# A change to a kernel

A Trainium2 kernel in raw Bass. Each change is traced through the code before it is run; then its result is given, and at the end why.

## The inputs

From the reference program:

~~~python
kernel_name = 'mk_adaln_ffn_d1_seqx_r8_26a2a9'
~~~

The reference program's inputs, by name, type and shape:

~~~text
x: float32 [32, 32, 256]
itok_B_0_7: int32 [32]
L0_cond_Wg: float32 [256, 1024]
L0_cond_Wu: float32 [256, 1024]
L0_cond_Wd: float32 [1024, 256]
L0_cond_Ag: float32 [8, 256, 16]
L0_cond_Bg: float32 [8, 16, 1024]
L0_cond_Au: float32 [8, 256, 16]
L0_cond_Bu: float32 [8, 16, 1024]
L0_cond_Ad: float32 [8, 1024, 16]
L0_cond_Bd: float32 [8, 16, 256]
L0_ffn_ln_w: float32 [256]
L0_ffn_ff_ln_w: float32 [256]
L0_ffn_wq: float32 [256, 2048]
L0_ffn_wk: float32 [256, 512]
L0_ffn_wv: float32 [256, 512]
L0_ffn_wo: float32 [2048, 256]
L0_ffn_wg: float32 [256, 16]
L0_ffn_w1: float32 [16, 256, 256]
L0_ffn_w3: float32 [16, 256, 256]
L0_ffn_w2: float32 [16, 256, 256]
~~~

## The kernel

This version passes the check below. Parts that the changes do not touch are left out, as marked.

~~~python
from contextlib import ExitStack
import numpy as np
import concourse.bass as bass
from concourse import mybir
ALU = mybir.AluOpType
ACT = mybir.ActivationFunctionType
F32 = mybir.dt.float32
F32R = mybir.dt.float32r
BF16 = mybir.dt.bfloat16
I32 = mybir.dt.int32
U32 = mybir.dt.uint32
AX = mybir.AxisListType
P = 128
SEQ = 32
D = 256
KD = D // P
T = 1024
NT = T // P
SPT = P // SEQ
GROUP = 512
NG = T // GROUP
TPG = GROUP // P
# ... lines 23 to 28 left out
HEADS, KVH, HD = 32, 8, 64
QPK = HEADS // KVH
KVP = KVH // 2
HALF = KVH * SPT // 2
QKC = (HEADS + KVH) * HD // GROUP
NE, TOPK = 16, 4
EPS = 1e-5
SCALE = 1.0 / 8.0
WG, WU, BG, BU, WD, AD, MCOLS = 0, 256, 512, 640, 768, 1024, 1152
# ... lines 38 to 49 left out
HXR, XSR, YR, NACC = 4, 8, 6, 3
ROWS_DVE = NT - 2
TOP, INDEX, FLOATS, HIT, SEL, COUNT = 1, 2, 3, 4, 5, 6
W13, W13_LO, WCOLS, W2COLS = 0, KD * 2 * D, KD * 4 * D, KD * D
# ... lines 54 to 56 left out
def build(nc, x, seq_adapter, cond_head, cond_w, qkv_w, wo_w, gate_w, expert_w, norms, consts, ff_row, route_tab, out):
    with ExitStack() as ctx:
        cursor = [nc.sbuf_base + 31 & ~31]
        def sb(name, shape, dt=F32):
            size = mybir.dt.size(dt) * int(np.prod(shape[1:]))
            t = nc.alloc_sbuf_tensor_at(name, shape, dt, offset=cursor[0])
            cursor[0] += size + 31 & ~31
            assert cursor[0] <= nc.sbuf_usable_end, (name, cursor[0], nc.sbuf_usable_end)
            return t
        def pair(name, shape):
            return sb(name + "_hi", shape, F32R), sb(name + "_lo", shape, F32R)
        def sem(name):
            return ctx.enter_context(nc.semaphore(name))
        def ps(name, shape):
            return ctx.enter_context(nc.psum_tensor(name, shape, F32))
        resid = sb("resid", [P, NT, D])
        ident = sb("ident", [P, P])
# ... lines 74 to 84 left out
        rstd1 = sb("rstd1", [P, NT])
# ... lines 86 to 99 left out
        xa_parts = [pair("xa0", [P, 2, GROUP]), None]
        xa = sb("xa", [P, 2, GROUP])
        xT[1] = pair("xT1", [P, KD, GROUP])
        xa_parts[1] = pair("xa1", [P, 2, GROUP])
        da_hi, da_lo = pair("da", [P, GROUP])
        silu_g = sb("silu_g", [P, 2, GROUP])
        act = sb("act", [P, 2, GROUP])
# ... lines 107 to 120 stand in the diff
        top8 = sb("top8", [P, NT, 8])
# ... lines 122 to 129 stand in the diff
        sel = sb("sel", [P, NT, NE], BF16)
# ... lines 131 to 136 stand in the diff
        v_blk = sb("v_blk", [P, 2, KVH, SPT, HD], F32R)
        probs_at = cursor[0]
        pT_hi, pT_lo = pair("pT", [P, KVH, P])
        shared = probs_end = cursor[0]
        cursor[0] = probs_at
        o_rows = sb("o_rows", [P, SPT, KVP, P])
        assert cursor[0] == shared
        qc = sb("qc", [P, 2, GROUP])
        qs = sb("qs", [P, 2, GROUP])
        qr = sb("qr", [P, QKC, GROUP])
        shared = cursor[0]
# ... lines 148 to 159 stand in the diff
        acc_rows = [nc.alloc_sbuf_tensor_at(f"acc_rows{i}", [P, NT, D], F32, offset=qkv_at + 4 * i * NT * D) for i in range(NACC)]
        cursor[0] = qkv_at + 4 * NE * WCOLS
        msilu = sb("msilu", [P, D])
        mact = sb("mact", [P, 2, D])
        mactT = sb("mactT", [P, KD * P])
        cursor[0] = probs_end
# ... lines 166 to 171 stand in the diff
        ends = sb("ends", [1, NE])
        full = sb("full", [1, NE, CAP - 1])
# ... lines 174 to 186 left out
        ringA = ps("ringA", [P, 2, GROUP])
        ringT = ps("ringT", [P, 2, GROUP])
        wide = ps("wide", [P, 4, GROUP])
# ... lines 190 to 201 left out
        xT_full, xT_hi_done, xT_lo_done = sem("xT_full"), sem("xT_hi_done"), sem("xT_lo_done")
        xa_full, xa_masked = sem("xa_full"), sem("xa_masked")
# ... lines 204 to 210 stand in the diff
        c_full = sem("c_full")
        meansq1_done, shifted1_done, rstd1_done = sem("meansq1_done"), sem("shifted1_done"), sem("rstd1_done")
# ... lines 213 to 217 left out
        qk_full, qk_read, qk_roped = sem("qk_full"), sem("qk_read"), sem("qk_roped")
        kT_zero, blocks_zero, v_spread = sem("kT_zero"), sem("blocks_zero"), sem("v_spread")
# ... lines 220 to 222 left out
        prob_done, zsum_done, zinv_done = sem("prob_done"), sem("zsum_done"), sem("zinv_done")
        pT_full, pT_hi_done, pT_lo_done = sem("pT_full"), sem("pT_hi_done"), sem("pT_lo_done")
        o_full, o_normed = sem("o_full"), sem("o_normed")
        oT_full, oT_hi_done, oT_lo_done = sem("oT_full"), sem("oT_hi_done"), sem("oT_lo_done")
# ... lines 227 to 229 left out
        route_ready, fill_ready, fill_out, ffw_in, tab_in = (sem(n) for n in ("route_ready", "fill_ready", "fill_out", "ffw_in", "tab_in"))
        acc_set, id_set = sem("acc_set"), sem("id_set")
        FILLS, ACC_SETS = 9, NACC + 1
# ... lines 233 to 239 left out
        hx_out = [sem(f"hx_out{i}") for i in range(HXR)]
# ... lines 241 to 269 left out
        def wait(eng, semaphore, value):
            if isinstance(value, int) and value <= 0:
                return
            eng.wait_ge(semaphore, value)
# ... lines 274 to 279 left out
        def attn_bank(t):
            return wide[:, 3, D:2 * D] if isinstance(t, int) and t == 0 else ringT[:, 1, D:2 * D]
# ... lines 282 to 286 left out
        down_bank = [wide[:, i, 0:D] for i in range(2)]
        xs_bank = [wide[:, 2 + i, 0:KD * P] for i in range(2)]
        act_bank = [ringA[:, i, 0:KD * P] for i in range(2)]
        def turned(c, part, qT):
            if c > 0:
                return [(qT[:, c - 1, :, :].rearrange("p s (g q) -> p g s q", g=QPK),
                         ringT[:, c % 2, :].rearrange("p (g s q) -> p g s q", g=QPK, s=SPT))]
# ... lines 294 to 301 stand in the diff
        block = ctx.enter_context(nc.Block())
        @block.sync
        def _(sp):
            def raw(n, src, cols):
                wait(sp, lo_done, n - 1)
# ... lines 307 to 396 left out
        def _(pool):
# ... lines 398 to 411 left out
            def split(n):
# ... lines 413 to 416 left out
                pool.tensor_tensor(**lo_part(lo, staging[:, n % 2, 0:hi.shape[-1]], hi)).then_inc(lo_done, 1)
# ... lines 418 to 425 left out
            def row_scales(g):
# ... lines 427 to 430 left out
                pool.tensor_tensor(rstd1[:, cols], shifted1[:, cols],
                                   cst[:, C_EXP:C_EXP + 1].broadcast_to([P, TPG]), ALU.pow).then_inc(rstd1_done, 1)
            pool.wait_ge(powers_set, 2)
            row_scales(0)
# ... lines 435 to 441 stand in the diff
                wait(pool, qkT_full, QKC * t)
                cos = qc[:, c % 2, :].rearrange("p (h f d) -> p h f d", f=2, d=HD // 2)
                sin = qs[:, c % 2, :].rearrange("p (h f d) -> p h f d", f=2, d=HD // 2)
                rot = qr[:, c, :].rearrange("p (h f d) -> p h f d", f=2, d=HD // 2)
                for f in range(2):
                    last = pool.tensor_tensor(rot[:, :, f, :], cos[:, :, f, :], sin[:, :, 1 - f, :], ALU.add)
                last.then_inc(qk_roped, 1)
            def shift(t, half):
                pool.wait_ge(zmax_done, 2 * t + half + 1)
# ... lines 451 to 453 left out
            def moe_rows(t):
                if t == 0:
                    pool.wait_ge(ffw_in, 16)
                if t >= HXR:
                    pool.wait_ge(hx_out[t % HXR], 16 * TOPK * (t // HXR))
# ... lines 459 to 472 left out
            def scatter(m, k):
                if k == 0:
                    pool.wait_ge(slot_done, m + 1)
                    pool.wait_ge(id_set, m + 1)
                    if m < ROWS_DVE:
                        pool.wait_ge(h2_ready, m + 1)
                    else:
                        pool.wait_ge(last_rows, m - ROWS_DVE + 1)
                    pool.wait_ge(gates_done, m + 1)
                    if m == 0:
                        pool.wait_ge(fill_out, 16 * FILLS)
                pool.indirect_dma_start(out=rows_dram, out_offset=bass.IndirectOffsetOnAxis(slot[:, m, k:k + 1], 0),
                                        in_=hx[:, m % HXR, :], in_offset=None, bounds_check=SLOTS + P - 1
                                        ).then_inc(hx_out[m % HXR], 16)
# ... lines 487 to 526 left out
            def gates(m):
                pool.wait_ge(ginv_done, m + 1)
                pool.tensor_tensor(hx[:, m % HXR, WT:WT + NE], picked[:, m, :], ginv[:, m:m + 1].broadcast_to([P, NE]),
                                   ALU.mult).then_inc(gates_done, 1)
            def send(m):
                gates(m)
                for k in range(TOPK):
                    scatter(m, k)
# ... lines 535 to 540 left out
            pool.tensor_tensor(wg_f[:, :, :], staging[:, n % 2, 0:KD * NE].rearrange("p (k n) -> p k n", k=KD),
                               cst[:, C_FF:C_FF + KD].unsqueeze(2).broadcast_to([P, KD, NE]), ALU.mult).then_inc(wg_scaled, 1)
# ... lines 543 to 546 left out
            pool.tensor_tensor(**lo_part(wg_lo[:, :, :], wg_f[:, :, :], wg_hi[:, :, :])).then_inc(lo_done, 1)
            attend(1, moe=False)
            attend(2)
            for t in range(3, NT - 2):
                attend(t)
# ... lines 552 to 561 stand in the diff
            send(t - 2)
            pick(t - 1)
            send(t - 1)
            moe_rows(t)
            pick(t)
            send(t)
            pool.wait_ge(acc_set, 16 * ACC_SETS)
            for b in range(NBLK):
                pool.wait_ge(y_done, b + 1)
                wait(pool, y_out[b % NACC], 16 * (b // NACC))
# ... lines 572 to 576 left out
        def _(act_e):
            def copy(out, in_, scale=None):
                if scale is None:
                    return act_e.activation(out, in_, ACT.Copy)
                return act_e.activation(out, in_, ACT.Copy, scale=scale)
# ... lines 582 to 590 left out
            def hidden(s):
                act_e.wait_ge(pair_full, s + 1)
                wait(act_e, act_done, s - 1)
                act_e.activation(silu_g[:, s % 2, :], gu[s % 2][0], ACT.Silu).then_inc(silu_done, 1)
                act_e.wait_ge(act_done, s + 1)
                wait(act_e, act_used, s - 1)
                copy(act_hi[:, s % 2, :], act[:, s % 2, :]).then_inc(act_hi_done, 1)
            def rows_out(g):
                act_e.wait_ge(c_full, g + 1)
                for i in range(TPG):
                    rows = wide[:, i // 2, (i % 2) * D:(i % 2 + 1) * D]
                    copy(resid[:, g * TPG + i, :], rows)
                    wait(act_e, meansq1_done, g * TPG + i)
                    act_e.activation(xa[:, 1, 0:D], rows, ACT.Square, scale=D ** -0.5,
                                     accum_out=meansq1[:, g * TPG + i:g * TPG + i + 1]).then_inc(meansq1_done, 1)
            def kl_hi(moe, attn):
                if moe is not None:
                    wait(act_e, logit_full, moe)
                    copy(h2T_hi[:, :, :].rearrange("p k n -> p (k n)"), kl_bank(moe)[:, 0:KD * P]).then_inc(h2T_hi_done, 1)
                if attn is not None:
                    for k in range(KD):
                        last = copy(hT_hi[:, k, :], attn_bank(attn)[:, k * P:(k + 1) * P],
                                    cst[:, C_LN + k:C_LN + k + 1])
# ... lines 614 to 620 stand in the diff
                act_e.wait_ge(x1_done, t + 1)
                act_e.wait_ge(meansq1_done, NT) if isinstance(t, int) and t == 0 else wait(act_e, meansq2_done, t)
                act_e.activation(squares[:, :], resid[:, t, :], ACT.Square, scale=D ** -0.5,
                                 accum_out=meansq2[:, t:t + 1]).then_inc(meansq2_done, 1)
            def turned_hi(t, chunks_):
                for c in chunks_:
                    act_e.wait_ge(qkT_full, QKC * t + c + 1)
                    for dst, src in turned(c, 0, qT_hi):
                        last = copy(dst, src)
# ... lines 630 to 636 stand in the diff
                    zv = z[:, half * 2:half * 2 + 2, :, :].rearrange("p a n k -> p (a n k)")
                    act_e.activation(zv, zv, ACT.Exp).then_inc(prob_done, 1)
            def probs_hi(t, j):
                act_e.wait_ge(pT_full, 2 * t + j + 1)
# ... lines 641 to 646 stand in the diff
            def gate_sum(m):
                act_e.wait_ge(picked_done, m + 1)
                act_e.activation(picked[:, m, :], picked[:, m, :], ACT.Copy, accum_out=gsum[:, m:m + 1]).then_inc(gsum_done, 1)
            def attend(t, before=True, moe=True, rows=True):
                if moe:
                    residual_square(t - 2)
                if before:
                    for a in range(1, KVP):
                        outputs_hi(t - 1, a)
                exponentials(t)
                for j in range(2):
# ... lines 658 to 664 stand in the diff
                if rows or moe:
                    act_e.wait_ge(kl_full, t + 3)
                    kl_hi(t - 2 if moe else None, t + 2 if rows else None)
                outputs_hi(t, 0)
# ... lines 669 to 702 left out
            def expert_hi(i):
                e = ORDER[i]
                act_e.wait_ge(ew_in[load_sem(i)], 32 if i < 4 else 64)
                copy(ew[:, e, W13:W13_LO], ew_raw[e][:, :]).then_inc(ew_hi_done, 1)
# ... lines 707 to 714 left out
            act_e.wait_ge(kl_full, NT + 2)
            kl_hi(t - 2, None)
# ... lines 717 to 739 stand in the diff
                act_e.wait_ge(xsT_full, b + 1)
                wait(act_e, m_full, b - 1)
                copy(xsT_hi[:, b % 2, :], xs_bank[b % 2]).then_inc(xsT_hi_done, 1)
            def silu(b):
                act_e.wait_ge(m_full, b + 1)
                wait(act_e, m_act, b)
                act_e.activation(msilu[:, :], gu_bank[b % 2][:, 0:D], ACT.Silu).then_inc(m_silu, 1)
            def scaled(b):
# ... lines 748 to 755 left out
                copy(y[:, b % YR, :], down_bank[b % 2], g).then_inc(y_done, 1)
            rows_hi(0)
            for b in range(NBLK + 3):
                if b + 1 < NBLK:
                    rows_hi(b + 1)
                if b >= 3:
# ... lines 762 to 769 stand in the diff
        def _(dve):
            def first_split(n):
                _src, hi, lo = chunks[n]
                dve.wait_ge(raw_in[n], 16)
                dve.wait_ge(hi_in[n], 16)
                dve.tensor_tensor(**lo_part(lo, staging[:, n, 0:hi.shape[-1]], hi)).then_inc(lo_done, 1)
# ... lines 776 to 781 stand in the diff
            dve.wait_ge(ids_in, 16)
            dve.wait_ge(mask_step, 1)
# ... lines 784 to 795 left out
            def masked(dst, g, src):
                picked = amask[:, g * TPG * SPT:(g + 1) * TPG * SPT].unsqueeze(2).broadcast_to([P, TPG * SPT, SEQ])
# ... lines 798 to 816 left out
            def kl_lo(moe, attn):
# ... lines 818 to 820 left out
                if attn is not None:
                    for k in range(KD):
                        last = dve.scalar_tensor_tensor(
# ... lines 824 to 827 left out
            def rope_products(t, c):
                dve.wait_ge(qk_full, QKC * t + c + 1)
                wait(dve, qk_roped, QKC * t + c - 1)
                heads = GROUP // HD
                src = ringA[:, c % 2, :].rearrange("p (h d) -> p h d", d=HD)
                for dst, col in ((qc, C_COS), (qs, C_SIN)):
                    table = cst[:, col:col + HD].unsqueeze(1).broadcast_to([P, heads, HD])
                    last = dve.tensor_tensor(dst[:, c % 2, :].rearrange("p (h d) -> p h d", d=HD), src, table, ALU.mult)
                last.then_inc(qk_read, 1)
# ... lines 837 to 839 left out
            def v_low(t):
                dve.wait_ge(v_hi_done, t + 1)
                dve.tensor_tensor(**lo_part(v[:, 1, :], ringA[:, 1, :], v[:, 0, :])).then_inc(v_lo_done, 1)
            def turned_low(t, c):
                dve.wait_ge(qkT_hi_done, QKC * t + c + 1)
                for (hi, src), (lo, _src) in zip(turned(c, 0, qT_hi), turned(c, 1, qT_lo)):
                    last = dve.tensor_tensor(**lo_part(lo, src, hi))
                last.then_inc(qkT_lo_done, 1)
# ... lines 848 to 877 left out
            v_low(0)
            for c in range(3, QKC):
                turned_low(0, c - 3)
                rope_products(0, c)
            for c in range(2, QKC):
                turned_low(0, c)
# ... lines 884 to 890 stand in the diff
                half = slice(j * 4, (j + 1) * 4)
                dve.tensor_tensor(**lo_part(pT_lo[:, half, :].rearrange("p a n -> p (a n)"), ringT[:, j, :],
# ... lines 893 to 899 stand in the diff
                for part, more in ((0, mask), (1, zv)):
                    if part:
                        dve.wait_ge(z_masked, 4 * t + (2 * half + 1))
                    src = wide[:, pairs, part * 2 * P:(part + 1) * 2 * P]
                    dve.scalar_tensor_tensor(out=zv, in0=src, scalar=SCALE, in1=more,
                                             op0=ALU.mult, op1=ALU.add).then_inc(z_masked, 1)
                dve.wait_ge(z_masked, 4 * t + (2 * half + 2))
                dve.tensor_reduce(zmax[:, half * HALF:(half + 1) * HALF], z[:, pairs, :, :].rearrange("p a n k -> p (a n) k"),
                                  AX.X, ALU.max).then_inc(zmax_done, 1)
            def sums(t):
                dve.wait_ge(prob_done, 2 * t + 2)
                dve.tensor_reduce(zsum[:, :], z[:, :, :, :].rearrange("p a n k -> p (a n) k"), AX.X, ALU.add).then_inc(zsum_done, 1)
                dve.wait_ge(zsum_done, t + 1)
                dve.reciprocal(zinv[:, :, :, :].rearrange("p a j s -> p (a j s)"), zsum[:, :]).then_inc(zinv_done, 1)
            def norm(t, pairs):
                dve.wait_ge(o_full, t + 1)
                dve.wait_ge(zinv_done, t + 1)
                for a in pairs:
                    inv = zinv[:, a, :, :].unsqueeze(3).broadcast_to([P, 2, SPT, HD])
                    dve.tensor_tensor(o_rows[:, :, a, :].rearrange("p s (j d) -> p j s d", j=2),
                                      wide[:, a, :].rearrange("p (j s d) -> p j s d", j=2, s=SPT), inv, ALU.mult).then_inc(o_normed, 1)
            def last_moe_rows(m):
                if m == ROWS_DVE:
                    dve.wait_ge(ffw_in, 16)
                dve.wait_ge(hx_out[m % HXR], 16 * TOPK * (m // HXR))
                dve.wait_ge(x1_done, m + 1)
                dve.wait_ge(rstd2_done, m + 1)
                dve.scalar_tensor_tensor(out=hx[:, m % HXR, 0:D], in0=resid[:, m, :], scalar=rstd2[:, m:m + 1], in1=ffw[:, :],
                                         op0=ALU.mult, op1=ALU.mult).then_inc(last_rows, 1)
# ... lines 929 to 958 left out
            def gate_scale(m):
                dve.wait_ge(gsum_done, m + 1)
                dve.reciprocal(ginv[:, m:m + 1], gsum[:, m:m + 1]).then_inc(ginv_done, 1)
            def attend(t, before=True, moe=True, rows=True):
# ... lines 963 to 971 left out
                if before:
                    outputs_low(t - 1, 2)
                    outputs_low(t - 1, 3)
                if t >= 4:
                    gate_scale(t - 4)
                rope_products(t + 1, 1)
                probs_low(t, 0)
                probs_low(t, 1)
# ... lines 980 to 992 stand in the diff
                turned_low(t + 1, 4)
                if rows or moe:
                    rows_low(t - 2 if moe else None, t + 2 if rows else None)
                outputs_low(t, 0)
                if before:
# ... lines 998 to 1008 left out
            def expert_lo(i):
                e = ORDER[i]
                dve.wait_ge(ew_hi_done, i + 1)
                dve.tensor_tensor(**lo_part(ew[:, e, W13_LO:WCOLS], ew_raw[e][:, :], ew[:, e, W13:W13_LO])).then_inc(ew_lo_done, 1)
# ... lines 1013 to 1025 stand in the diff
            place(t - 3)
            slots(t - 3)
            sums(t)
            gate_scale(t - 3)
            norm(t, range(KVP))
            read_logits(t - 2)
# ... lines 1032 to 1048 stand in the diff
            slots(t - 1)
# ... lines 1050 to 1063 stand in the diff
            def act_turned(b):
                dve.wait_ge(mT_full, b + 1)
                wait(dve, d_full, b)
                dve.tensor_copy(mactT[:, :], act_bank[b % 2]).then_inc(mT_done, 1)
            def gated(b):
                dve.wait_ge(m_silu, b + 1)
                wait(dve, mT_full, b - 1)
                dve.tensor_tensor(mact[:, b % 2, :], msilu[:, :], gu_bank[b % 2][:, D:2 * D], ALU.mult).then_inc(m_act, 1)
            def block_table():
# ... lines 1073 to 1079 left out
                dve.tensor_tensor(earlier[:, :, :], tab[:, R_TRI:R_BLK].rearrange("o (e f) -> o e f", f=NE),
                                  more[:, :].unsqueeze(1).broadcast_to([1, NE, NE]), ALU.mult).then_inc(tab_step, 1)
# ... lines 1082 to 1085 left out
                dve.tensor_tensor(over[:, :, :], tab[:, R_BLK:R_OFF].unsqueeze(2).broadcast_to([1, NDYN, NE]),
                                  end_blk[:, :].unsqueeze(1).broadcast_to([1, NDYN, NE]), ALU.is_ge).then_inc(tab_step, 1)
# ... lines 1088 to 1094 left out
                dve.tensor_reduce(row_sum[:, :], passed[:, :, :], AX.X, ALU.add).then_inc(tab_step, 1)
                dve.wait_ge(tab_step, 9)
# ... lines 1097 to 1112 stand in the diff
                for h in range(NT // 2):
                    tiles = slice(2 * h, 2 * h + 2)
                    rows = acc_rows[b % NACC][:, tiles, :]
                    dve.wait_ge(acc_in[i * NT // 2 + h], 16)
                    wait(dve, acc_summed, (i - 1) * NT // 2 + h + 1)
                    if b < NBLK - 1:
                        dve.tensor_tensor(resid[:, tiles, :], resid[:, tiles, :], rows, ALU.add).then_inc(acc_summed, 1)
                    else:
                        dve.tensor_tensor(rows, rows, resid[:, tiles, :], ALU.add).then_inc(out_rows, 1)
        @block.tensor
        def _(pe):
            def product(out, st, mv, first, last):
                terms = ((st[0], mv[0]), (st[0], mv[1]), (st[1], mv[0]))
                for i, (a, b) in enumerate(terms):
                    mm = pe.matmul(out, a, b, start=first and i == 0, stop=last and i == 2, skip_group_check=True)
                return mm
            def turn_x(g, k):
# ... lines 1130 to 1132 left out
                for i in range(TPG):
                    mm = pe.transpose(xT_bank(g, k)[:, i * P:(i + 1) * P], x_rows[:, i, k * P:(k + 1) * P], ident[:, :])
                mm.then_inc(xT_full, 1)
            def x_adapters(g, i):
# ... lines 1137 to 1139 left out
                for k in range(KD):
                    pe.wait_ge(xT_lo_done, KD * g + k + 1)
                    c = (AG, AU)[i] + k * P
                    mm = product(xa_bank(g, i), (head_hi[:, c:c + P], head_lo[:, c:c + P]),
                                 (xT[g][0][:, k, :], xT[g][1][:, k, :]), k == 0, k == KD - 1)
                mm.then_inc(xa_full, 1)
            def gate_up(s):
# ... lines 1147 to 1157 left out
                for i, c in enumerate((BG, BU)):
                    pe.wait_ge(xa_lo_done, 2 * g + i + 1)
                    mm = product(gu[m % 2][i], (cw_hi[:, m, c:c + P], cw_lo[:, m, c:c + P]),
                                 (xa_parts[g][0][:, i, :], xa_parts[g][1][:, i, :]), False, True)
                mm.then_inc(pair_full, 1)
            def down(s):
                g, m, h = s // MH, s % MH, s % 2
                pe.wait_ge(act_lo_done, s + 1)
                if m == 0:
                    wait(pe, meansq1_done, TPG * g)
# ... lines 1168 to 1171 left out
                mm = product(wide[:, 2, :], (cw_hi[:, m, AD:AD + P], cw_lo[:, m, AD:AD + P]),
                             (act_hi[:, h, :], act_lo[:, h, :]), m == 0, m == MH - 1)
                mm.then_inc(act_used, 1)
            def down_b(g):
                pe.wait_ge(da_lo_done, g + 1)
                for i in range(TPG):
                    tok = slice(i * P, (i + 1) * P)
                    mm = product(wide[:, i // 2, (i % 2) * D:(i % 2 + 1) * D], (da_hi[:, tok], da_lo[:, tok]),
                                 (head_hi[:, BD:BD + D], head_lo[:, BD:BD + D]), False, i % 2 == 1)
                mm.then_inc(c_full, 1)
            def rows_turned(moe, attn):
                if moe is not None:
                    pe.wait_ge(x1_done, moe + 1)
                    for k in range(KD):
                        mm = pe.transpose(kl_bank(moe)[:, k * P:(k + 1) * P], resid[:, moe, k * P:(k + 1) * P], ident[:, :])
# ... lines 1187 to 1193 stand in the diff
                    pe.wait_ge(lo_done, FIRST_QKV + c + 1)
                if c == 0:
                    pe.wait_ge(hT_lo_done, t + 1)
                    wait(pe, x1_done, t - 2)
                elif c == 1:
                    wait(pe, v_lo_done, t)
                    wait(pe, logit_read, t - 3)
                    wait(pe, placed_done, t - 4)
                elif isinstance(t, int) and t == 0 and c in (3, QKC):
                    pe.wait_ge(*((v_lo_done, 1) if c == 3 else (qk_read, 2)))
                else:
                    pe.wait_ge(qk_read, QKC * t + c - 1)
                for k in range(KD):
                    mm = product(ringA[:, c % 2, :], (hT_hi[:, k, :], hT_lo[:, k, :]),
                                 (qkvw_hi[:, c, k, :], qkvw_lo[:, c, k, :]), k == 0, k == KD - 1)
                mm.then_inc(qk_full if c < QKC else v_full, 1)
            def turn_qk(t, c):
                pe.wait_ge(qk_roped, QKC * t + c + 1)
                if isinstance(t, int) and t == 0 and c == 0:
                    pe.wait_ge(act_done, MH * NG)
# ... lines 1214 to 1217 left out
                for n in range(GROUP // P):
                    mm = pe.transpose(ringT[:, c % 2, n * P:(n + 1) * P], qr[:, c, n * P:(n + 1) * P], ident[:, :])
                mm.then_inc(qkT_full, 1)
            def scores(t, half):
# ... lines 1222 to 1224 left out
                for a in range(2 * half, 2 * half + 2):
                    pe.wait_ge(qkT_lo_done, QKC * t + a + 2)
                    bank = wide[:, a, :].rearrange("p (x s k) -> p x s k", x=4, s=SPT)
                    for s in range(SPT):
                        k_ = kT_blk[:, a, s, :, :, :].rearrange("p x j k -> p (x j k)")
                        for i, qT in enumerate((qT_hi, qT_lo)):
                            mm = pe.matmul(bank[:, :, s, :], qT[:, a, s, :], k_, start=i == 0, stop=i == 1, skip_group_check=True)
                mm.then_inc(s_full, 1)
            def turn_p(t, j, before):
# ... lines 1234 to 1240 left out
                for a in range(KVP):
                    n = j * 4 + a
                    rows = z[:, n // 2, (n % 2) * SPT:(n % 2 + 1) * SPT, :].rearrange("p s k -> p (s k)")
                    mm = pe.transpose(ringT[:, j, a * P:(a + 1) * P], rows, ident[:, :])
                mm.then_inc(pT_full, 1)
            def heads_out(t):
                pe.wait_ge(v_lo_done, t + 1)
                pe.wait_ge(v_spread, 16 * SPT * (t + 1))
                for h in range(KVH):
# ... lines 1250 to 1252 left out
                    mm = product(wide[:, h // 2, (h % 2) * D:(h % 2 + 1) * D], (pT_hi[:, h, :], pT_lo[:, h, :]), v_, True, True)
                mm.then_inc(o_full, 1)
            def turn_o(t, a):
                pe.wait_ge(o_normed, KVP * t + a + 1)
                if a < 2 and isinstance(t, int) and t == NT - 1:
                    pe.wait_ge(*((pT_lo_done, 2 * NT) if a == 0 else (h2T_lo_done, NT - 2)))
                elif a == 0:
                    pe.wait_ge(qkT_lo_done, QKC * (t + 2))
                elif a == 1:
                    if not isinstance(t, int) or t + 2 < NT:
                        pe.wait_ge(hT_lo_done, t + 3)
                    if isinstance(t, int):
                        wait(pe, h2T_lo_done, t - 1)
                else:
                    pe.wait_ge(oT_lo_done, KVP * t + a - 1)
                for s in range(SPT):
                    mm = pe.transpose(ringT[:, a % 2, s * P:(s + 1) * P], o_rows[:, s, a, :], ident[:, :])
                mm.then_inc(oT_full, 1)
            def attention_out(t, part, attn=True):
                if part == 0:
                    pe.wait_ge(oT_lo_done, KVP * (t + 1))
                    if isinstance(t, int) and t == 0:
                        pe.wait_ge(lo_done, FIRST_WO + OCHUNKS)
                    if attn:
                        pe.wait_ge(qk_read, QKC * (t + 3))
# ... lines 1278 to 1290 stand in the diff
                gate_up(s)
                if s == MH + 1:
# ... lines 1293 to 1318 left out
            def bank_read(logits_of, ranks_of):
                wait(pe, logit_read, logits_of)
                wait(pe, placed_done, ranks_of)
            def logits(m):
                pe.wait_ge(h2T_lo_done, m + 1)
                pe.wait_ge(v_lo_done, min(m + 4, NT))
                for k in range(KD):
                    mm = product(logit_bank, (h2T_hi[:, k, :], h2T_lo[:, k, :]),
                                 (wg_hi[:, k, :], wg_lo[:, k, :]), k == 0, k == KD - 1)
                mm.then_inc(logit_full, 1)
            def ranks(m):
                if m == 0:
                    pe.wait_ge(route_ready, 4)
                pe.wait_ge(hit_step, COUNT * m + SEL)
# ... lines 1333 to 1338 stand in the diff
                    turn_o(t - 1, 1)
                scores(t, 1)
                project(t + 1, 0)
                if before:
                    turn_o(t - 1, 2)
                    turn_o(t - 1, 3)
# ... lines 1345 to 1350 left out
                if before:
# ... lines 1352 to 1356 left out
                    for c in range(2, QKC):
                        attention_out(t - 1, c - 1)
                        turn_qk(t + 1, c)
                    attention_out(t - 1, QKC - 1)
                    attention_out(t - 1, QKC)
                else:
# ... lines 1363 to 1372 stand in the diff
                if before:
                    attention_out(t - 1, QKC + 1)
                turn_o(t, 0)
                if before:
                    attention_out(t - 1, QKC + 2)
# ... lines 1378 to 1403 left out
            attention_out(t - 1, 2, False)
            attention_out(t - 1, 3, False)
            bank_read(t - 2, t - 2)
# ... lines 1407 to 1416 stand in the diff
                attention_out(t, part, False)
                if part == 0:
                    rows_turned(t - 1, None)
                if part == 3:
# ... lines 1421 to 1431 left out
            pe.matmul(ends_bank, all_ones[:, :], before_[:, NT, :], start=True, stop=True, skip_group_check=True).then_inc(ends_full, 1)
            def rows_in_turned(b):
                pe.wait_ge(xs_in[b % XSR], 16 * (b // XSR + 1))
                wait(pe, xsT_lo_done, b - 1)
                for k in range(KD):
                    mm = pe.transpose(xs_bank[b % 2][:, k * P:(k + 1) * P], xs[:, b % XSR, k * P:(k + 1) * P], ident[:, :])
                mm.then_inc(xsT_full, 1)
            def gate_up_e(b, e):
# ... lines 1440 to 1442 left out
                for k in range(KD):
# ... lines 1444 to 1446 left out
                    mm = product(gu_bank[b % 2], (xsT_hi[:, b % 2, tok], xsT_lo[:, b % 2, tok]), w, k == 0, k == KD - 1)
                mm.then_inc(m_full, 1)
            def act_turn(b):
                pe.wait_ge(m_act, b + 1)
                wait(pe, mT_done, b - 1)
                for k in range(KD):
                    mm = pe.transpose(act_bank[b % 2][:, k * P:(k + 1) * P], mact[:, b % 2, k * P:(k + 1) * P], ident[:, :])
                mm.then_inc(mT_full, 1)
            def down_e(b, e):
                pe.wait_ge(mT_done, b + 1)
                wait(pe, y_done, b - 1)
                for k in range(KD):
                    w = ew2[:, bass.ds(e, 1), k * D:(k + 1) * D].rearrange("p o n -> p (o n)")
                    mm = pe.matmul(down_bank[b % 2], mactT[:, k * P:(k + 1) * P], w, start=k == 0, stop=k == KD - 1)
# ... lines 1461 to 1470 left out
            def keep_clock(n):
                for _ in range(n):
                    pe.matmul(gu_bank[1], ident[:, :], resid[:, 0:2, :].rearrange("p t d -> p (t d)"), start=True, stop=True,
                              skip_group_check=True)
# ... lines 1475 to 1492 left out
def lay_out(inputs):
# ... lines 1494 to 1513 left out
    half = HD // 2
# ... lines 1515 to 1537 left out
~~~

## The check

Each version is built for the chip and then run in the instruction-level simulator with its race detector on. The run must end, and the outputs must be finite and agree with the reference within bounds. A version can fail by a data race, a semaphore race, a deadlock, NaN or inf, wrong values, a read of memory that it has not written, or a refusal by the build. The simulator fills memory that was never written with NaN and refuses most reads of bytes that still belong to an earlier tile.

## Change 1, to the kernel above

~~~diff
--- before.py
+++ after.py
@@ -107,14 +107,14 @@
         act_hi, act_lo = pair("actp", [P, 2, GROUP])
         fill = sb("fill", [P, ROW])
         cursor[0] = overlay
-        hrow = sb("hrow", [P, 2, D])
+        hrow = sb("hrow", [P, 1, D])
+        squares = sb("squares", [P, D])
         hT_hi, hT_lo = pair("hT", [P, KD, P])
         wo_hi, wo_lo = pair("wo", [P, KVP * QPK, D])
         hole = cursor[0]
         h2T_hi, h2T_lo = pair("h2T", [P, KD, P])
         hx = sb("hx", [P, HXR, ROW])
         ffw = sb("ffw", [P, D])
-        squares = sb("squares", [P, D])
         below_diag = sb("below_diag", [P, P], BF16)
         all_ones = sb("all_ones", [P, P], BF16)
         logit = sb("logit", [P, NT, NE])
@@ -122,8 +122,6 @@
         topi = sb("topi", [P, NT, 8], U32)
         topf = sb("topf", [P, NT, TOPK])
         negmax = sb("negmax", [P, NT])
-        ex = sb("ex", [P, NT, NE])
-        picked = sb("picked", [P, NT, NE])
         gsum = sb("gsum", [P, NT])
         ginv = sb("ginv", [P, NT])
         hit = sb("hit", [P, NT, TOPK, NE])
@@ -131,6 +129,7 @@
         before_ = sb("before_", [P, NT + 1, NE], BF16)
         placed = sb("placed", [P, TOPK, NE])
         slot = sb("slot", [P, NT, TOPK], I32)
+        v = sb("v", [P, 2, GROUP], F32R)
         assert cursor[0] <= hole + 4 * KD * T * 2, cursor[0] - hole
         cursor[0] = hole + 4 * KD * T * 2
         kT_blk = sb("kT_blk", [P, KVP, SPT, 2, 2, SEQ], F32R)
@@ -148,12 +147,12 @@
         qT_hi, qT_lo = pair("qT", [P, KVP, SPT, P])
         after = cursor[0]
         z = sb("z", [P, KVP, 2 * SPT, SEQ])
-        cursor[0] = after
-        v = sb("v", [P, 2, GROUP], F32R)
         zmax = sb("zmax", [P, KVH * SPT])
         zsum = sb("zsum", [P, KVH * SPT])
         zinv = sb("zinv", [P, KVP, 2, SPT])
         oT_hi, oT_lo = pair("oT", [P, KVP * QPK, P])
+        ex = sb("ex", [P, NT, NE])
+        picked = sb("picked", [P, NT, NE])
         end_of_attention = cursor[0]
         ew = nc.alloc_sbuf_tensor_at("ew", [P, NE, WCOLS], F32R, offset=qkv_at)
         ew_raw = [nc.alloc_sbuf_tensor_at(f"ew_raw{e}", [P, W13_LO], F32, offset=qkv_at + 4 * (e * WCOLS + W13_LO)) for e in range(NE)]
@@ -166,6 +165,8 @@
         ew2 = sb("ew2", [P, NE, W2COLS])
         xs = nc.alloc_sbuf_tensor_at("xs", [P, XSR, ROW], F32, offset=staging_at)
         assert XSR * ROW <= 2 * MCOLS
+        last_oT = [nc.alloc_sbuf_tensor_at(f"last_oT{i}", [P, QPK, P], F32R, offset=cursor[0] - 4 * W2COLS * (NE - 10) + 4 * QPK * P * i)
+                   for i in range(2)]
         y = sb("y", [P, YR, D])
         xsT_hi, xsT_lo = pair("xsT", [P, 2, KD * P])
         tab = sb("tab", [1, RCOLS])
@@ -204,7 +205,7 @@
         xa_hi_done, xa_lo_done = sem("xa_hi_done"), sem("xa_lo_done")
         da_masked, da_hi_done, da_lo_done = sem("da_masked"), sem("da_hi_done"), sem("da_lo_done")
         silu_done = sem("silu_done")
-        act_done = sem("act_done")
+        act_done, act_zero = sem("act_done"), sem("act_zero")
         act_hi_done = sem("act_hi_done")
         act_lo_done = sem("act_lo_done")
         act_used = sem("act_used")
@@ -294,8 +295,12 @@
             bank = ringT[:, 0, :].rearrange("p (a s k) -> p a s k", a=KVP, s=SPT)
             rows = [slice(j * HD, (j + 1) * HD) for j in range(2)]
             return [(kT_blk[row, :, :, part, j, :], bank[row, :, :, :]) for j, row in enumerate(rows)]
-        def o_turned(a, oT):
-            return (oT[:, a * QPK:(a + 1) * QPK, :].rearrange("p g (s q) -> p g s q", s=SPT),
+        def oT_heads(t, a, part):
+            if isinstance(t, int) and t == NT - 1 and a == KVP - 1:
+                return last_oT[part][:, :, :]
+            return (oT_hi, oT_lo)[part][:, a * QPK:(a + 1) * QPK, :]
+        def o_turned(t, a, part):
+            return (oT_heads(t, a, part).rearrange("p g (s q) -> p g s q", s=SPT),
                     ringT[:, a % 2, :].rearrange("p (s g q) -> p g s q", s=SPT, g=QPK))
         def lo_part(lo, full, hi):
             return dict(out=lo, in0=full, in1=hi.bitcast(F32), op=ALU.subtract)
@@ -435,7 +440,7 @@
             pool.wait_ge(rstd1_done, 1)
             def attention_rows(t):
                 wait(pool, kl_full, t)
-                pool.tensor_tensor(hrow[:, 1, :], resid[:, t, :], rstd1[:, bass.ds(t, 1)].broadcast_to([P, D]),
+                pool.tensor_tensor(hrow[:, 0, :], resid[:, t, :], rstd1[:, bass.ds(t, 1)].broadcast_to([P, D]),
                                    ALU.mult).then_inc(h_ready, 1)
             def rope_add(t, c):
                 pool.wait_ge(qk_read, QKC * t + c + 1)
@@ -552,10 +557,12 @@
             attend(NT - 2, rows=False)
             t = NT - 1
             moe_rows(t - 2)
+            gates(t - 4)
             for half in range(2):
                 shift(t, half)
+                for k in range(2):
+                    scatter(t - 4, 2 * half + k)
             pick(t - 3)
-            send(t - 4)
             send(t - 3)
             pick(t - 2)
             moe_rows(t - 1)
@@ -614,7 +621,6 @@
                     last.then_inc(hT_hi_done, 1)
             def v_part(t):
                 act_e.wait_ge(v_full, t + 1)
-                wait(act_e, zsum_done, t)
                 wait(act_e, v_spread, 16 * SPT * t)
                 copy(v[:, 0, :], ringA[:, 1, :]).then_inc(v_hi_done, 1)
             def residual_square(t):
@@ -630,7 +636,7 @@
                     last.then_inc(qkT_hi_done, 1)
             def outputs_hi(t, a):
                 act_e.wait_ge(oT_full, KVP * t + a + 1)
-                copy(*o_turned(a, oT_hi)).then_inc(oT_hi_done, 1)
+                copy(*o_turned(t, a, 0)).then_inc(oT_hi_done, 1)
             def exponentials(t):
                 for half in range(2):
                     act_e.wait_ge(z_shifted, 2 * t + half + 1)
@@ -641,6 +647,9 @@
                 copy(pT_hi[:, j * 4:(j + 1) * 4, :].rearrange("p a n -> p (a n)"), ringT[:, j, :]).then_inc(pT_hi_done, 1)
             def gates_exp(m):
                 act_e.wait_ge(hit_step, COUNT * m + TOP)
+                if m == 0:
+                    act_e.wait_ge(fill_out, 16 * FILLS)
+                    act_e.wait_ge(acc_set, 16 * ACC_SETS)
                 copy(negmax[:, m:m + 1], top8[:, m, 0:1], -1.0).then_inc(negmax_done, 1)
                 act_e.wait_ge(negmax_done, m + 1)
                 act_e.activation(ex[:, m, :], logit[:, m, :], ACT.Exp, bias=negmax[:, m:m + 1]).then_inc(exp_done, 1)
@@ -658,7 +667,7 @@
                     probs_hi(t, j)
                 if t >= 3:
                     gates_exp(t - 3)
-                first_turned = 1 if before else 3
+                first_turned = 1 if before else 2
                 turned_hi(t + 1, range(first_turned))
                 v_part(t + 1)
                 turned_hi(t + 1, range(first_turned, QKC))
@@ -717,23 +726,24 @@
             gate_sum(t - 3)
             for i in range(2):
                 expert_hi(i)
-            for a in range(KVP):
+            for a in range(2):
                 outputs_hi(t, a)
             gates_exp(t - 2)
+            for a in range(2, KVP):
+                outputs_hi(t, a)
             residual_square(t - 1)
             gate_sum(t - 2)
-            expert_hi(2)
             act_e.wait_ge(kl_full, NT + 3)
             kl_hi(t - 1, None)
+            expert_hi(2)
             gates_exp(t - 1)
-            for i in range(3, 5):
-                expert_hi(i)
             gate_sum(t - 1)
             residual_square(t)
             act_e.wait_ge(kl_full, NT + 4)
             kl_hi(t, None)
             gates_exp(t)
             gate_sum(t)
+            act_e.activation(ex[:, 0, 0:1], ex[:, 0, 0:1], ACT.Silu)
             act_e.wait_ge(ends_full, 1)
             copy(ends[:, :], ends_bank[0:1, :]).then_inc(ends_done, 1)
             def rows_hi(b):
@@ -762,8 +772,8 @@
                     if b - 3 == NE:
                         act_e.wait_ge(tab_done, 2)
                     scaled(b - 3)
-                if b + 5 < NE:
-                    expert_hi(b + 5)
+                if b + 3 < NE:
+                    expert_hi(b + 3)
                 if b < NBLK:
                     silu(b)
         @block.vector
@@ -776,6 +786,7 @@
             def x_low(g, k):
                 dve.wait_ge(xT_hi_done, KD * g + k + 1)
                 dve.tensor_tensor(**lo_part(xT[g][1][:, k, :], xT_bank(g, k), xT[g][0][:, k, :])).then_inc(xT_lo_done, 1)
+            dve.memset(act[:, 0, :], 0.0).then_inc(act_zero, 1)
             x_low(0, 0)
             first_split(0)
             x_low(0, 1)
@@ -884,7 +895,7 @@
             rows_low(None, 1)
             def outputs_low(t, a):
                 dve.wait_ge(oT_hi_done, KVP * t + a + 1)
-                dve.tensor_tensor(**lo_part(o_turned(a, oT_lo)[0], o_turned(a, oT_hi)[1], o_turned(a, oT_hi)[0])
+                dve.tensor_tensor(**lo_part(o_turned(t, a, 1)[0], o_turned(t, a, 0)[1], o_turned(t, a, 0)[0])
                                   ).then_inc(oT_lo_done, 1)
             def probs_low(t, j):
                 dve.wait_ge(pT_hi_done, 2 * t + j + 1)
@@ -893,7 +904,6 @@
                                             pT_hi[:, half, :].rearrange("p a n -> p (a n)"))).then_inc(pT_lo_done, 1)
             def mask_scores(t, half):
                 dve.wait_ge(s_full, 2 * t + half + 1)
-                dve.wait_ge(v_spread, 16 * SPT * (t + 1))
                 pairs = slice(half * 2, half * 2 + 2)
                 mask = cst[:, C_MASK:C_MASK + 2 * P].unsqueeze(1).broadcast_to([P, 2, 2 * P])
                 zv = z[:, pairs, :, :].rearrange("p a n k -> p a (n k)")
@@ -980,13 +990,22 @@
                 rope_products(t + 1, 2)
                 rope_products(t + 1, 3)
                 sums(t)
-                rope_products(t + 1, 4)
-                turned_low(t + 1, 0)
-                norm(t, (0,))
-                turned_low(t + 1, 1)
-                norm(t, (1,))
-                turned_low(t + 1, 2)
-                v_low(t + 1)
+                if before:
+                    rope_products(t + 1, 4)
+                    turned_low(t + 1, 0)
+                    norm(t, (0,))
+                    turned_low(t + 1, 1)
+                    norm(t, (1,))
+                    turned_low(t + 1, 2)
+                    v_low(t + 1)
+                else:
+                    turned_low(t + 1, 0)
+                    rope_products(t + 1, 4)
+                    turned_low(t + 1, 1)
+                    norm(t, (0,))
+                    v_low(t + 1)
+                    turned_low(t + 1, 2)
+                    norm(t, (1,))
                 norm(t, (2,))
                 turned_low(t + 1, 3)
                 norm(t, (3,))
@@ -1013,13 +1032,13 @@
             dve.wait_ge(eidx_f_done, 1)
             t = NT - 1
             slots(t - 4)
+            gate_scale(t - 4)
             hits(t - 3)
             mask_scores(t, 0)
             outputs_low(t - 1, 1)
             mask_scores(t, 1)
             outputs_low(t - 1, 2)
             outputs_low(t - 1, 3)
-            gate_scale(t - 4)
             for j in range(2):
                 probs_low(t, j)
             rows_low(t - 2, None)
@@ -1032,17 +1051,16 @@
             outputs_low(t, 0)
             outputs_low(t, 1)
             hits(t - 2)
+            expert_lo(0)
             outputs_low(t, 2)
+            outputs_low(t, 3)
             residual(t - 1)
-            outputs_low(t, 3)
-            last_moe_rows(t - 1)
             place(t - 2)
             slots(t - 2)
             gate_scale(t - 2)
-            for i in range(2):
-                expert_lo(i)
             rows_low(t - 1, None)
-            expert_lo(2)
+            last_moe_rows(t - 1)
+            expert_lo(1)
             read_logits(t - 1)
             hits(t - 1)
             place(t - 1)
@@ -1050,14 +1068,12 @@
             gate_scale(t - 1)
             residual(t)
             rows_low(t, None)
-            last_moe_rows(t)
             read_logits(t)
             hits(t)
+            last_moe_rows(t)
             place(t)
             slots(t)
             gate_scale(t)
-            for i in range(3, 5):
-                expert_lo(i)
             def rows_lo(b):
                 dve.wait_ge(xsT_hi_done, b + 1)
                 dve.tensor_tensor(**lo_part(xsT_lo[:, b % 2, :], xs_bank[b % 2], xsT_hi[:, b % 2, :])).then_inc(xsT_lo_done, 1)
@@ -1097,16 +1113,16 @@
                 dve.tensor_tensor(row_sum[:, :], row_sum[:, :], tab[:, R_OFF:RCOLS], ALU.add).then_inc(tab_step, 1)
                 dve.wait_ge(tab_step, 10)
                 dve.tensor_scalar(blk_rows[:, :], row_sum[:, :], float(SLOTS), None, ALU.min).then_inc(tab_done, 1)
-            dve.wait_ge(hx_out[t % HXR], 16 * TOPK * NT // HXR)
             block_table()
+            expert_lo(2)
             rows_lo(0)
             for b in range(NBLK + 2):
                 if b + 1 < NBLK:
                     rows_lo(b + 1)
                 if b >= 2:
                     act_turned(b - 2)
-                if b + 5 < NE:
-                    expert_lo(b + 5)
+                if b + 3 < NE:
+                    expert_lo(b + 3)
                 if b < NBLK:
                     gated(b)
             for i, b in enumerate(range(NBLK - NACC, NBLK)):
@@ -1187,7 +1203,7 @@
                 if attn is not None:
                     pe.wait_ge(h_ready, attn + 1)
                     for k in range(KD):
-                        mm = pe.transpose(attn_bank(attn)[:, k * P:(k + 1) * P], hrow[:, 1, k * P:(k + 1) * P], ident[:, :])
+                        mm = pe.transpose(attn_bank(attn)[:, k * P:(k + 1) * P], hrow[:, 0, k * P:(k + 1) * P], ident[:, :])
                 mm.then_inc(kl_full, 1)
             def project(t, c):
                 if isinstance(t, int) and t == 0:
@@ -1278,13 +1294,20 @@
                     else:
                         pe.wait_ge(x1_done, t)
                 for n in range(2 * part, 2 * part + 2):
-                    mm = product(ringA[:, 0, 0:D], (oT_hi[:, n, :], oT_lo[:, n, :]), (wo_hi[:, n, :], wo_lo[:, n, :]),
+                    st = [oT_heads(t, n // QPK, i)[:, n % QPK, :] for i in range(2)]
+                    mm = product(ringA[:, 0, 0:D], st, (wo_hi[:, n, :], wo_lo[:, n, :]),
                                  n == 0, n == KVP * QPK - 1)
                 if part == OPARTS - 1:
                     mm.then_inc(y_full, 1)
+            def first_clock(n):
+                for _ in range(n):
+                    pe.matmul(wide[:, 0, :], act[:, 0, 0:P], act[:, 0, :], start=True, stop=True, skip_group_check=True)
+            pe.wait_ge(act_zero, 1)
+            first_clock(1)
             pe.wait_ge(ident_done, 1)
             for k in range(KD):
                 turn_x(0, k)
+            first_clock(1)
             for i in range(2):
                 x_adapters(0, i)
             for s in range(MH * NG):
@@ -1333,6 +1356,10 @@
                 pe.matmul(rank_bank, below_diag[:, :], sel[:, m, :], start=True, stop=False, skip_group_check=True)
                 pe.matmul(rank_bank, all_ones[:, :], before_[:, m, :], start=False, stop=True, skip_group_check=True
                           ).then_inc(rank_full, 1)
+            def unread_products(n):
+                for _ in range(n):
+                    pe.matmul(ringA[:, 0, :], ident[:, :], resid[:, 0:2, :].rearrange("p t d -> p (t d)"), start=True, stop=True,
+                              skip_group_check=True)
             def attend(t, before=True, moe=True, rows=True):
                 scores(t, 0)
                 if before:
@@ -1363,10 +1390,14 @@
                     turn_qk(t + 1, 0)
                     turn_qk(t + 1, 1)
                     project(t + 1, 4)
+                    project(t + 1, QKC)
                     turn_qk(t + 1, 2)
-                    project(t + 1, QKC)
+                    pe.wait_ge(qk_read, QKC * 2)
+                    unread_products(1)
                     turn_qk(t + 1, 3)
+                    unread_products(1)
                     turn_qk(t + 1, 4)
+                    unread_products(1)
                 if rows or moe:
                     pe.wait_ge(qkT_lo_done, QKC * (t + 1) + 4)
                     rows_turned(t - 2 if moe else None, t + 2 if rows else None)
@@ -1407,10 +1438,12 @@
             logits(t - 2)
             turn_o(t, 0)
             turn_o(t, 1)
-            for a in range(2, KVP):
-                attention_out(t - 1, 2 * a, False)
-                attention_out(t - 1, 2 * a + 1, False)
-                turn_o(t, a)
+            attention_out(t - 1, 4, False)
+            attention_out(t - 1, 5, False)
+            turn_o(t, 2)
+            turn_o(t, 3)
+            attention_out(t - 1, 6, False)
+            attention_out(t - 1, 7, False)
             bank_read(t - 1, t - 2)
             ranks(t - 2)
             for part in range(OPARTS):
~~~

### Trace

1. The hunks, in order.
 - `hrow` shrinks to one row and `squares` follows it.
 - `ex` and `picked` leave the hole and `v` enters it. `v` no longer aliases `z`, and `ex`/`picked` come after `oT`.
 - `last_oT` is laid inside `ew2`.
 - New semaphore `act_zero`.
 - `o_turned(t, a, part)` goes through `oT_heads`.
 - Pool: `hrow[:, 0]`; in the tail, `gates(t - 4)` and its scatters are interleaved with `shift`.
 - ACT: `v_part` loses the `zsum_done` wait; `gates_exp(0)` gains two waits; `first_turned` becomes 2; the tail is reordered; a one-column Silu is added; experts are split at b+3.
 - DVE: memset of `act[:, 0, :]`; `mask_scores` loses the `v_spread` wait; attend and tail orders change; a `hx_out` wait is removed.
 - PE: `first_clock`, `unread_products`, and `turn_o(t, 2..3)` before parts 6 and 7.

2. Space in the hole, limit 4·2·1024·2 = 16384 bytes. Without hx: h2T 2048, ffw 1024, below_diag 256, all_ones 256, logit 512, top8 256, topi 256, topf 128, negmax/gsum/ginv 96, hit 2048, sel 256, before_ 288, placed 256, slot 128, v 4096. The sum is 11904, leaving 4480 for hx, which is 4·4·ROW, so ROW must be at most 280. ROW's value is left out. It holds D + NE = 272 columns and presumably an id; `XSR * ROW <= 2 * MCOLS` only gives 288. A row of 273 takes 4384 bytes and fits with 96 spare. This stays slightly open.

3. `z` and `v` are both 4096 bytes, so with `v` gone `zmax` starts directly after `z`, at the offset it had before. `hrow` plus `squares` occupy the two rows of old `hrow`, so `hT` does not move. Both PE and Pool now name row 0, so the read matches its writer.

4. Do the removed `v` waits protect anything else? `v_low(t+1)` overwrites `v[:, 1]`, read by the spread DMAs of t. It waits `v_hi_done` t+2; ACT raised that after `wait(act_e, v_spread, 16 * SPT * t)` with its argument t+1. The DMA read is therefore covered. `z` no longer shares bytes with `v`; `mask_scores(t)` follows `turn_p(t-1)` through `s_full` in PE order. PE still waits `v_spread` in `heads_out`. Closed. First write of `v`: after `v_full` of project(0, 5), which follows the phase-one products on PE as far as the printed parts show.

5. `ex` is first written in `gates_exp(0)`, now behind `fill_out` and `acc_set` at full count; `picked` is first written by Pool after the exponential. Those waits guard earlier DMA readers of the bytes. Could they hang? The issue points of the `acc_set` DMAs are left out, so this is not decided; nothing printed ties them to the gates. The added `ACT.Silu` works on `ex[:, 0, 0:1]`, whose reader pick(0) was waited for through `picked_done` in `gate_sum(0)`. Bytes are written and ordered.

6. `first_clock`: the memset writes all 512 columns of `act[:, 0, :]`; PE waits `act_zero` 1. Both operands are fp32, and the output is one bank wide. DVE overwrites `act` for s=0 only through `silu_done`, `pair_full` and later PE products; the Trainium skill's TensorE page says matmuls start and complete in program order. Bank `wide[:, 0]` is written again after `turn_x(0, k)`; would that destroy `xT_bank(0, k)`? The definition is left out. The printed early uses of `wide` are 2 for `da`, 0 and 1 for rows, half of 3 for attention; no printed line puts `xT` there.

7. `unread_products` at the `before=False` attend, t=0: the wait is `qk_read` 10. DVE gives counts 6..10 for rope_products(1, 0..4), so all readers of `ringA[:, 0]` (c = 0, 2, 4) are finished. c=5 lies in bank 1. The next real write there, project(2, 0), starts afresh in PE order. `resid` rows 0 and 1 were written by `rows_out(0)`, and `down` for g=1 waited `meansq1_done` 4; residual(0) writes only after a later `y_full`. Ordered.

8. Can that wait cycle? DVE: turned_low(1, 0), rope_products(1, 4), turned_low(1, 1), norm, v_low, turned_low(1, 2). PE issues turn_qk 0, 1, project 4, project 5, turn_qk 2, then the wait. turned_low(1, 0) needs turn_qk 0; rope 4 needs project 4; both are issued. Project 5 needs `qk_read` 9, i.e. ropes 0 to 3, earlier on DVE. ACT takes turns 0, 1, then `v_part(1)`, which needs project 5; then turn 2. turn_qk 4 needs turned_low(1, 2), after `v_low(1)`; `v_hi_done` does not need turn 3 or 4. No cycle.

9. Last tile, t=7. PE: parts 4 and 5 of tile 6 read heads 8..11, then turn_o(7, 2), turn_o(7, 3), then parts 6 and 7 read heads 12..15. ACT's write for a=2 follows `oT_full`, so heads 8..11 are free. For a=3 it goes to `last_oT`, leaving heads 12..15 intact. turn_o(7, 3) needs `oT_lo_done` 30, given by outputs_low(7, 1), which DVE runs earlier. `attention_out(7)` picks `last_oT[part]` for n // 4 == 3. Names agree.

10. `last_oT` bytes: ew2 ends at probs_end + 32768; minus 12288 gives +20480, up to +24576. That is expert slots 10 and 11 of ew2, and inside qT_hi (+18432 to +26624). scores(7) read qT before `oT_full` for tile 7, so that is ordered. The DMA into ew2[10..11] must come after the last output product; its waits are in the unprinted sync block. Unresolved, though the slot choice is specific.

11. Pool tail: gates(3) waits `ginv_done` 4 before shift(7, 0). DVE gate_scale(3) is moved before mask_scores(7, 0), and needs `gsum_done` 4. Could ACT's gate_sum(3) lie behind exponentials(7), which needs the shift? The call is left out. In a normal attend, gate_scale(t-4) precedes rope_products(t+1, 1) and probs_low(t, 0), while ACT runs exponentials, probs and turns without a gate_sum between. gate_sum(t-4) must thus have run in the previous attend, after its turns. By that pattern, gate_sum(3) is in attend(6). No cycle by the pattern. Scatter(3) needs slots(3), which is earlier on DVE.

12. Remaining tail. DVE hits(5) follows outputs_low(7, 1); ACT gates_exp(5) follows outputs_hi(7, 1), so no cross-wait. expert_lo(0) follows ACT's expert_hi(0). residual(6) needs parts 6 and 7, issued after turn_o(7, 3), whose needs are met. gate_scale(5) needs pick(5), which follows send(4), whose gate_scale(4) is earlier. last_moe_rows(6) needs `rstd2` after residual_square(6); available. last_moe_rows(7) needs moe_rows(7), after send(6), whose gate_scale(6), slots(6) and last_rows 1 are all earlier on DVE. Closed.

13. Experts: both engines do 0, 1, 2, then b+3 at b=0..12, reaching 15 once each, in the same order. Expert b's low part is three trips ahead of its block. The removed `hx_out[3]` wait of 128 preceded `block_table`; does picked, now at probs_end + 56192, meet table tiles? xsT ends near +43008, and the tables would need 13 KiB more to reach picked. Their sizes are partly left out; tab, ends and full start well below.

14. No printed line fails. The riskiest new access is ACT's write of `last_oT` over qT, closed for qT by `act_e.wait_ge(oT_full, KVP * t + a + 1)`; the ew2 load, ROW, `acc_set` and the `xT` bank rest on unseen lines. The forecast is a pass, with a data race as the main alternative.

Verdict before the run: it passes the check (chance of passing: 77 in 100).

### Result

The version passed the check. It also gave the right result on a Trainium2 chip.

## Why change 1 passed

A near version failed with a data race:

~~~text
RaceCondition: Single-core race (core 0)
WRITE(oT_hi_132) without proper synchronization with prior op READ(oT_hi_132) which is PE instruction #2085, but this WRITE is only synchronized with PE instructions through #2083.
Prior Instruction I-7066 :  PE Matmult out=[dt.float32@ringA_set:[[1024, 128], [1, 256]]] in=[dt.float32r@wo_lo_98_set+3072:[[4096, 128], [1, 256]], dt.float32r@oT_hi_132_set+1536:[[2048, 128], [1, 128]]] start_tensor_calc=False stop_tensor_calc=False tile_size=(128, 128) tile_position=(0, 0) 
[cut]
~~~

From that version to this one:

~~~diff
--- before.py
+++ after.py
@@ -166,4 +166,6 @@
         xs = nc.alloc_sbuf_tensor_at("xs", [P, XSR, ROW], F32, offset=staging_at)
         assert XSR * ROW <= 2 * MCOLS
+        last_oT = [nc.alloc_sbuf_tensor_at(f"last_oT{i}", [P, QPK, P], F32R, offset=cursor[0] - 4 * W2COLS * (NE - 10) + 4 * QPK * P * i)
+                   for i in range(2)]
         y = sb("y", [P, YR, D])
         xsT_hi, xsT_lo = pair("xsT", [P, 2, KD * P])
@@ -294,6 +296,10 @@
             rows = [slice(j * HD, (j + 1) * HD) for j in range(2)]
             return [(kT_blk[row, :, :, part, j, :], bank[row, :, :, :]) for j, row in enumerate(rows)]
-        def o_turned(a, oT):
-            return (oT[:, a * QPK:(a + 1) * QPK, :].rearrange("p g (s q) -> p g s q", s=SPT),
+        def oT_heads(t, a, part):
+            if isinstance(t, int) and t == NT - 1 and a == KVP - 1:
+                return last_oT[part][:, :, :]
+            return (oT_hi, oT_lo)[part][:, a * QPK:(a + 1) * QPK, :]
+        def o_turned(t, a, part):
+            return (oT_heads(t, a, part).rearrange("p g (s q) -> p g s q", s=SPT),
                     ringT[:, a % 2, :].rearrange("p (s g q) -> p g s q", s=SPT, g=QPK))
         def lo_part(lo, full, hi):
@@ -631,5 +637,5 @@
             def outputs_hi(t, a):
                 act_e.wait_ge(oT_full, KVP * t + a + 1)
-                copy(*o_turned(a, oT_hi)).then_inc(oT_hi_done, 1)
+                copy(*o_turned(t, a, 0)).then_inc(oT_hi_done, 1)
             def exponentials(t):
                 for half in range(2):
@@ -890,5 +896,5 @@
             def outputs_low(t, a):
                 dve.wait_ge(oT_hi_done, KVP * t + a + 1)
-                dve.tensor_tensor(**lo_part(o_turned(a, oT_lo)[0], o_turned(a, oT_hi)[1], o_turned(a, oT_hi)[0])
+                dve.tensor_tensor(**lo_part(o_turned(t, a, 1)[0], o_turned(t, a, 0)[1], o_turned(t, a, 0)[0])
                                   ).then_inc(oT_lo_done, 1)
             def probs_low(t, j):
@@ -1289,5 +1295,6 @@
                         pe.wait_ge(x1_done, t)
                 for n in range(2 * part, 2 * part + 2):
-                    mm = product(ringA[:, 0, 0:D], (oT_hi[:, n, :], oT_lo[:, n, :]), (wo_hi[:, n, :], wo_lo[:, n, :]),
+                    st = [oT_heads(t, n // QPK, i)[:, n % QPK, :] for i in range(2)]
+                    mm = product(ringA[:, 0, 0:D], st, (wo_hi[:, n, :], wo_lo[:, n, :]),
                                  n == 0, n == KVP * QPK - 1)
                 if part == OPARTS - 1:
~~~

The easiest place to break was the tail's new PE order. `turn_o(t, 3)` is now issued before `attention_out(t - 1, 6, False)` and part 7, which read heads 12 to 15 of tile 6. ACT's copy for tile 7, a=3 waits only `act_e.wait_ge(oT_full, KVP * t + a + 1)`, that is 32, and that count is raised by `turn_o(7, 3)`, ahead of those products.

With the old `o_turned(a, oT_hi)` the copy lands on heads 12 to 15 while PE may still read them. The near version's message shows this: a write of `oT_hi` against a PE matmul reading `oT_hi_132_set+1536`. Rows are 2048 elements and heads 128, so 1536 is head 12, with the write ordered only through PE #2083 and the read at #2085. The part of the message shown does not name the writer, but `outputs_hi` holds the only printed write of `oT_hi`, and only its a=3 copy covers head 12.

Here `return last_oT[part][:, :, :]` sends tile 7, a=3 elsewhere, and `attention_out` reads it through `oT_heads(t, n // QPK, i)`. For a=2 the turn still follows parts 4 and 5, so `oT_full` orders that write after the reads of heads 8 to 11.

The rule, from the code and the message: a semaphore raised by one PE instruction does not cover reads that PE issues later.

The trace in hindsight. Step 9 decided it: heads 12 to 15 are still to be read when `oT_full` reaches 32, and `last_oT` takes the write. Step 10's offsets recount: 32768 − 12288 = 20480, and two parts of 2048 bytes end at 24576, within slots 10 and 11. Step 2's sum of 11904 and its 280-column limit also recount.

Steps 2, 5, 6, 10, 11 and 13 rested partly on left-out lines: ROW, the `acc_set` DMAs, `xT_bank`, the `ew2` loads, the place of `gate_sum(3)` and the table sizes. The pass settles these for the simulator: the space fits, nothing hangs, and no race is reported on the `ew2` load. The separate run on the chip gave the right result.

To carry over. When a PE transpose that raises a semaphore is moved ahead of matmuls, check whether the buffer written behind that semaphore is still read by those later matmuls; if so, the write needs a later count or other bytes.
